# A change to a kernel

A Trainium2 kernel in raw Bass. Each change is traced through the code before it is run; then its result is given, and at the end why.

## The inputs

The reference program's inputs, by name, type and shape:

~~~text
L0_attn_x: float32 [16, 256, 128]
L0_attn_Wq: float32 [128, 128]
L0_attn_Wk: float32 [128, 128]
L0_attn_Wv: float32 [128, 128]
L0_attn_Wo: float32 [128, 128]
L0_ffn_Wr: float32 [8, 128]
L0_ffn_A: float32 [8, 64, 128]
L0_ffn_Bw: float32 [8, 128, 64]
L1_attn_Wq: float32 [128, 128]
L1_attn_Wk: float32 [128, 128]
L1_attn_Wv: float32 [128, 256]
L1_attn_Wg: float32 [128, 256]
L1_attn_Wo: float32 [256, 128]
L1_attn_gn_weight: float32 [64]
L1_ffn_Wqkv: float32 [6, 128, 3072]
L1_ffn_q_scale: float32 [6, 64]
L1_ffn_k_scale: float32 [6, 64]
L1_ffn_Wo: float32 [6, 1024, 128]
L1_ffn_ln_g: float32 [6, 128]
L1_ffn_ln_b: float32 [6, 128]
L1_ffn_W1: float32 [6, 128, 682]
L1_ffn_b1: float32 [6, 682]
L1_ffn_W2: float32 [6, 341, 128]
L1_ffn_b2: float32 [6, 128]
~~~

## The kernel

This version passes the check below. Parts that the changes do not touch are left out, as marked.

~~~python
from contextlib import ExitStack
import numpy as np
import concourse.bass as bass
from concourse import mybir
F32 = mybir.dt.float32
BF16 = mybir.dt.bfloat16
ALU = mybir.AluOpType
ACT = mybir.ActivationFunctionType
AX = mybir.AxisListType.X
P = 128
B, T, D = 16, 256, 128
PAD = 40
TILES = T // P
NEG = -1e30
EPS = 1e-5
CH = 512
NCH = B * T // CH
BEHIND = 2
PER = CH // T
# ... lines 20 to 23 left out
RH, RK, RV = 4, 32, 64
DEPTH, WH, WD, WIN = 6, 16, 64, 32
INNER = WH * WD
HALF = 8
STEPS = TILES * (WH // HALF)
NPAIR = HALF // 2
NWIN = P // WIN
MLP = 341
MC, MG = 114, 3
# ... lines 33 to 38 left out
r_weighted r_scaled r_kmasked
r_gated r_turned r_took r_wo r_added r_ready
w_shifted0 w_shifted1 w_fused w_fused_taken0 w_fused_taken1 w_qk w_q_squared w_k_squared w_k_rotated w_q_rotated w_sums w_guarded
# ... lines 42 to 48 stand in the diff
def scoped(phase):
    def run(nc, sem, *args):
        with ExitStack() as stack:
            phase(nc, sem, lambda name, shape: stack.enter_context(nc.sbuf_tensor(name, shape, F32)), *args)
    return run
def program(nc, h, out):
    def sb(name, shape):
        return nc.alloc_sbuf_tensor(name, shape, F32)
    sems = {}
    def sem(name):
        if name not in sems:
            sems[name] = nc.alloc_semaphore(name)
        return sems[name]
# ... lines 62 to 68 stand in the diff
    banks = nc.alloc_psum_tensor("banks", [P, 8, 512], F32)
    a_w = sb("a_w", [P, 4, P])
    a_hm = sb("a_hm", [P, 4])
# ... lines 72 to 85 left out
    w_qk = sb("w_qk", [P, 2 * INNER])
    w_v = sb("w_v", [P, WH // 2, P])
    w_o = sb("w_o", [P, WH // 2, P])
    w_base = sb("w_base", [P, 2 * TILES, 2 * WD])
    w_scl = sb("w_scl", [P, 2 * WD])
    w_tab = sb("w_tab", [P, 2 * TILES, 2 * WD])
    w_mask = sb("w_mask", [P, TILES, 2, P])
    m_w1 = sb("m_w1", [P, 2 * MG, MC])
    m_w2 = sb("m_w2", [MC, MG, P])
    m_col = sb("m_col", [P, 3 + 2 * MG])
    loaded = sem("loaded")
    n_loads = [0]
    with nc.Block() as block:
        @block.sync
        def _(sp):
            def load(dst, src):
# ... lines 102 to 116 left out
            sp.sem_inc(sem("m_residual"), NCH)
            sp.wait_ge(loaded, 16 * n_loads[0])
        @block.vector
        def _(dve):
# ... lines 121 to 123 left out
            nc.vector.memset(eps_col[:], EPS)
    layer_norm(nc, sem, 0, xT, norm, logv, mean_w, eps_col, banks)
    head_attention(nc, sem, xT, norm, banks, ident, a_w, a_hm, a_mask)
    layer_norm(nc, sem, 1, xT, norm, logv, mean_w, eps_col, banks)
    experts(nc, sem, xT, norm, banks, ident, e_wr, e_a, e_b, e_spread, e_before)
    layer_norm(nc, sem, 2, xT, norm, logv, mean_w, eps_col, banks)
    retention(nc, sem, xT, norm, logv, banks, ident, eps_col, r_w, r_wv, r_wg, r_wo, r_gn, r_tab, r_decay, r_hm)
    layer_norm(nc, sem, 3, xT, norm, logv, mean_w, eps_col, banks)
    kept = sb("kept", [P, B, T])
    moved = sem("moved")
# ... lines 134 to 140 stand in the diff
        def _(act):
            for b in range(0, B, PER):
# ... lines 143 to 150 stand in the diff
        def _(dve):
            for b in range(0, B, PER):
                nc.vector.tensor_tensor(kept[:, b:b + PER, :], kept[:, b:b + PER, :], xT[:, b:b + PER, PAD:PAD + T],
                                        ALU.add).then_inc(summed, 1)
        @block.sync
        def _(sp):
            for b in range(0, B, PER):
                sp.wait_ge(summed, b // PER + 1)
                sp.dma_start(out[:, b:b + PER, :], kept[:, b:b + PER, :]).then_inc(stored, 16)
            sp.wait_ge(stored, 16 * (B // PER))
def layer_norm(nc, sem, turn, xT, norm, logv, mean_w, eps_col, banks):
    mean_in, centred = sem("ln_mean"), sem("ln_centred")
    squared, var_in, logged = sem("ln_squared"), sem("ln_var"), sem("ln_logged")
    inverse, scaled = sem("ln_inverse"), sem("ln_scaled")
    done = NCH * turn
# ... lines 166 to 171 left out
    with nc.Block() as block:
        @block.tensor
        def _(pe):
            def variance(c):
                pe.wait_ge(squared, passed(done + c + 1))
                nc.tensor.matmul(banks[:, c, :], mean_w[:], chunk(logv, c), start=True, stop=True).then_inc(var_in, 1)
# ... lines 178 to 207 left out
def head_attention(nc, sem, sb, xT, norm, banks, ident, w, head_mask, mask):
# ... lines 209 to 222 left out
    S = {n: sem("a_" + n) for n in (
        "cleared xcopy proj qmasked vproj vtaken scored masked copied maxed centred0 centred1 exped turned "
        "taken valued logged inverse odone wo_done added").split()}
# ... lines 226 to 242 left out
    with nc.Block() as block:
# ... lines 244 to 249 left out
                pool.sem_inc(sem("gate"), 1)
# ... lines 251 to 268 left out
        def _(pe):
# ... lines 270 to 277 left out
                pe.sem_inc(sem("gate"), 1)
# ... lines 279 to 282 left out
            def iteration(j, k, b, n, live, more):
# ... lines 284 to 295 left out
                if live(0):
# ... lines 297 to 300 left out
                    pe.sem_inc(sem("gate"), 1)
                    for t in range(TILES):
                        for s in range(4):
                            rows = slice(32 * s, 32 * s + 32)
# ... lines 305 to 310 left out
                    pe.sem_inc(sem("gate"), 1)
                    if live(3):
                        pe.wait_ge(S["taken"], passed(n(3) * 3))
                        pe.sem_inc(sem("gate"), 1)
                    turn(0)
                    turn(1)
                if live(3):
# ... lines 318 to 322 left out
                        pe.sem_inc(sem("gate"), 1)
                        nc.tensor.matmul(banks[:, 6 + k3, :], zeros[:, 0:64].bitcast(BF16), zeros[:].bitcast(BF16),
                                         start=True, stop=False)
                    pe.sem_inc(sem("gate"), 1)
                    for t in range(TILES):
                        for add_up in range(2):
                            for s in range(4):
                                cols = slice(32 * j3, 32 * j3 + 32)
                                stationary = ones[:, cols] if add_up else v[k3][:, t, s, cols]
                                lo = T * add_up + P * t
# ... lines 333 to 339 left out
                    pe.sem_inc(sem("gate"), 1)
# ... lines 341 to 345 left out
                    pe.sem_inc(sem("gate"), 1)
# ... lines 347 to 353 left out
        def _(dve):
# ... lines 355 to 358 left out
            def add(b, k):
                dve.wait_ge(S["wo_done"], passed(b + 1))
                rows = xT[:, bass.ds(b, 1), PAD:PAD + T].rearrange("p b t -> p (b t)")
# ... lines 362 to 395 left out
        def _(act):
            nc.scalar.preload_act_table_set("natural_log_exp_and_others")
            def take_queries_keys(b, k):
                act.wait_ge(S["proj"], passed(b + 1))
                nc.scalar.activation(kT[k][:], banks[:, 7 - k, T:2 * T], ACT.Copy)
                for r in range(ROUNDS):
                    last = nc.scalar.activation(qm[k][:, r, :], banks[:, 7 - k, 0:T], ACT.Copy,
                                                scale=head_mask[:, r:r + 1])
# ... lines 404 to 410 left out
            def invert(b, k):
                act.wait_ge(S["valued"], passed(b * ROUNDS))
                nc.scalar.activation(rtotal[:], banks[:, 6 + k, T:2 * T], ACT.Ln).then_inc(S["logged"], 1)
                act.wait_ge(S["logged"], passed(b))
                nc.scalar.activation(rtotal[:], rtotal[:], ACT.Exp, scale=-1.0).then_inc(S["inverse"], 1)
# ... lines 416 to 450 left out
def experts(nc, sem, sb, xT, norm, banks, ident, wr, ea, eb, spread, before):
# ... lines 452 to 464 left out
    gated, mixed, made, applied, added = (sem("e_gated"), sem("e_mixed"), sem("e_made"), sem("e_applied"),
                                          sem("e_added"))
    steps = [0]
    with nc.Block() as block:
# ... lines 469 to 495 left out
        def _(dve):
# ... lines 497 to 520 left out
            with dve.Fori(0, B // 2) as i:
# ... lines 522 to 531 left out
                for k in range(2):
                    b = i * 2 + k
                    dve.wait_ge(applied, passed(b + 1))
                    rows = xT[:, bass.ds(b, 1), PAD:PAD + T].rearrange("p b t -> p (b t)")
# ... lines 536 to 541 left out
def retention(nc, sem, sb, xT, norm, spare, banks, ident, eps_col, w, wv, wg, wo, gn, tab, decay, head_mask):
# ... lines 543 to 553 left out
    power = sb("r_power", [P, TILES * RH])
# ... lines 555 to 557 left out
    squared, sums, ssum, inv = sem("r_squared"), sem("r_sums"), sem("r_ssum"), sem("r_inv")
    weighted, scaled = sem("r_weighted"), sem("r_scaled")
    gated, turned, took, wo_done, added = sem("r_gated"), sem("r_turned"), sem("r_took"), sem("r_wo"), sem("r_added")
    ready, kmasked = sem("r_ready"), sem("r_kmasked")
# ... lines 562 to 569 left out
    with nc.Block() as block:
# ... lines 571 to 577 left out
                    pool.sem_inc(sem("gate"), 1)
# ... lines 579 to 656 left out
        def _(dve):
            def iteration(i, k, live):
# ... lines 659 to 695 left out
                if live(2):
                    dve.wait_ge(wo_done, passed(i - 1))
                    rows = xT[:, bass.ds(i - 2, 1), PAD:PAD + T].rearrange("p b t -> p (b t)")
# ... lines 699 to 701 left out
        def _(act):
            def iteration(i, k, live):
                if live(0):
# ... lines 705 to 709 left out
                    nc.scalar.activation(v[k][:].rearrange("p t n -> p (t n)"), banks[:, 2, :], ACT.Copy)\
                        .then_inc(vgtaken, 1)
                if live(1):
                    act.wait_ge(summed, passed(i))
                    act.wait_ge(ssum, passed(i - 1))
                    nc.scalar.activation(osq[:].rearrange("p h d -> p (h d)"), banks[:, 7, :], ACT.Square)\
                        .then_inc(squared, 1)
                if live(2):
                    act.wait_ge(turned, passed(i - 1))
# ... lines 719 to 726 stand in the diff
    wvo = sb("w_vo", [P, WH, P])
    sq = sb("w_sq", [P, 2, HALF, WD])
    t1 = [sb(f"w_t1{i}", [P, 2 * HALF * WD]) for i in range(2)]
# ... lines 730 to 735 left out
    us = [sb(f"w_us{j}", [P, NWIN, 2, P]) for j in range(STEPS)]
# ... lines 737 to 744 left out
    def slot(buf, i, rows=P):
        return buf[0:rows, i * CH:(i + 1) * CH]
# ... lines 747 to 763 stand in the diff
        def one(j, seq, live, last=False):
            iteration(j, seq, lambda lag: layer * N + seq * STEPS + (j - lag + 1), live, last)
        for j in range(STEPS):
            one(j, 0, lambda lag: lag <= j)
        with eng.Fori(1, B - 1) as seq:
            for j in range(STEPS):
                one(j, seq, lambda lag: True)
        for j in range(STEPS):
# ... lines 772 to 788 left out
    with nc.Block() as block:
        @block.sync
        def _(sp):
            with sp.Fori(0, DEPTH) as layer:
                sp.wait_ge(M["residual"], finished(layer, 0))
                sp.sem_inc(sem("gate"), 1)
                sp.wait_ge(S["u_made"], passed(layer * N * 2 + N))
                sp.sem_inc(sem("gate"), 1)
                for dst, name in ((w1, "m_w1"), (w2, "m_w2"), (col, "m_col")):
                    sp.dma_start(dst[:], h[name][bass.ds(layer, 1)].squeeze(0)).then_inc(S["mlp_weights"], 16)
                sp.wait_ge(S["u_made"], passed((layer + 1) * N * 2))
                sp.sem_inc(sem("gate"), 1)
                sp.wait_ge(S["tabled"], passed(layer + 1))
                sp.sem_inc(sem("gate"), 1)
                sp.wait_ge(M["residual"], finished(layer, 2))
                sp.sem_inc(sem("gate"), 1)
                load_window_weights(sp, S["weights"], h, (layer + 1) % DEPTH, wqk, wv, wo, scl)
        @block.gpsimd
        def _(pool):
# ... lines 808 to 819 stand in the diff
                        nc.gpsimd.tensor_copy(xm[k][rows, :].rearrange("p (b t) -> p b t", b=PER),
                                              xT[rows, bass.ds(c * PER, PER), PAD - back:PAD - back + T])\
# ... lines 822 to 827 stand in the diff
                        pool.wait_ge(S[name], passed(n(0) * 2))
                        v1 = t1[j % 2][:, i * C:(i + 1) * C].rearrange("p (h s d) -> p h s d", s=2, d=WD // 2)
                        v2 = t2[j % 2][:, i * C:(i + 1) * C].rearrange("p (h s d) -> p h s d", s=2, d=WD // 2)
                        nc.gpsimd.tensor_tensor(v1, v1, v2[:, :, ::-1, :], ALU.add).then_inc(S["added"], 1)
                    if live(0):
                        add(1, "k_rotated")
                    if live(2) and j2 < 2:
# ... lines 835 to 837 left out
                        pool.sem_inc(sem("gate"), 1)
                        nc.gpsimd.tensor_copy(edge[j2][:], us[j2][:, NWIN - 1]).then_inc(S["edged"], 1)
                    if live(0):
                        add(0, "q_rotated")
                        pool.wait_ge(S["rnorm"], passed(n(0)))
                        pool.wait_ge(S["added"], passed(n(0) * 2))
                        for i in range(2):
                            v1 = t1[j % 2][:, i * C:(i + 1) * C].rearrange("p (h d) -> p h d", d=WD)
                            nc.gpsimd.tensor_tensor(v1, v1, rn[j % 2][:, i * HALF:(i + 1) * HALF].unsqueeze(2)
                                                    .broadcast_to([P, HALF, WD]), ALU.mult).then_inc(S["normed"], 1)
                    if live(2):
                        pool.wait_ge(S["inverse"], passed(n(2)))
# ... lines 850 to 859 stand in the diff
        def _(pe):
            def fuse(turn, part):
                for par in range(2):
                    if part == 1:
                        pe.wait_ge(S["fused_taken0"], passed(turn * 2 + par + 1))
                        pe.sem_inc(sem("gate"), 1)
                    rows = slice(64 * par, 64 * par + 64)
                    for g in range(NPAIR):
                        last = nc.tensor.matmul(fused_bank(par)[:, g], wv[rows, part * NPAIR + g, :],
                                                wo[rows, part * NPAIR + g, :], start=True, stop=True)
# ... lines 870 to 891 stand in the diff
                        pe.wait_ge(M["normed"], passed(done + c + 1))
                    if not early:
                        pe.wait_ge(M["made"], passed((done + c) * MG + m - 1))
                    pe.sem_inc(sem("gate"), 1)
                    for vg in range(2):
                        last = nc.tensor.matmul(banks[0:MC, pair[vg], :], w1[:, 2 * m + vg, :], nm[k],
                                                start=True, stop=True)
# ... lines 899 to 906 stand in the diff
                        last = nc.tensor.matmul(banks[:, DOWN[k], :], w2[:, m, :], hid[k][m],
                                                start=(m == 0), stop=(m == MG - 1))
                    last.then_inc(M["down"], 1)
                def iteration(j, seq, n, live, final):
                    t, hh = j // 2, j % 2
                    j1, j3 = (j - 1) % STEPS, (j - 3) % STEPS
                    x = xs[t]
                    tail = not live(0)
                    def project(i):
                        nc.tensor.matmul(banks[:, i, :], x[:], wqk[:, i * INNER + hh * C:i * INNER + (hh + 1) * C],
                                         start=True, stop=True).then_inc(S["qk"], 1)
                    def turn(i):
                        pe.wait_ge(S["normed"], passed((n(1) - 1) * 2 + i + 1))
                        pe.sem_inc(sem("gate"), 1)
                        for g in range(NPAIR):
                            lo = i * C + g * P
# ... lines 923 to 925 left out
                    def values(a):
                        if live(1) or a:
                            pe.wait_ge(S["u_taken"], passed((n(0) - 1) * 2 + a))
                        pe.sem_inc(sem("gate"), 1)
                        for w in (2 * a, 2 * a + 1):
                            lo = (w - 2 * a) * 2 * P
# ... lines 932 to 942 left out
                        pe.sem_inc(sem("gate"), 1)
# ... lines 944 to 954 left out
                            pe.wait_ge(S["residual"], passed(tiles(layer, j, seq, 4)))
                        elif hv == 0:
                            pe.wait_ge(M["residual"], finished(layer, 0))
                        pe.sem_inc(sem("gate"), 1)
# ... lines 959 to 975 left out
                    def scores():
# ... lines 977 to 980 left out
                        pe.sem_inc(sem("gate"), 1)
                        tk, hk = j1 // 2, j1 % 2
                        for par in range(2):
                            rows = slice(64 * par, 64 * par + 64)
                            bank = banks[:, 5 + par, 0:2 * P].rearrange("p (a g r) -> p g a r", a=2, r=WIN)
                            for g in range(NPAIR):
                                for w in range(NWIN):
                                    lo = tk * P + WIN * w
# ... lines 989 to 994 left out
                    if live(0):
# ... lines 996 to 1000 left out
                        if hh == 0:
                            pe.wait_ge(S[f"shifted{t}"], passed((layer * (B + 1 - t) + seq) * 2 + 2))
                        pe.sem_inc(sem("gate"), 1)
                        project(1)
                    if tail and j == 1:
                        pe.wait_ge(S["mlp_weights"], layer * 48 + 48)
                        pe.wait_ge(S["u_taken"], passed((layer + 1) * N * 2))
                        up(0, 0, 0, True)
                    if live(1):
                        if live(4):
                            pe.wait_ge(S["p_taken"], passed(n(4)))
                        elif not live(2):
                            pe.wait_ge(M["residual"], finished(layer, 0))
                        turn(0)
                    if live(0):
                        if live(1):
# ... lines 1017 to 1024 stand in the diff
                        pe.wait_ge(S["y_taken"], passed(tiles(layer, j, seq, 4)))
                        pe.sem_inc(sem("gate"), 1)
                        nc.tensor.transpose(banks[:, 7, P:2 * P], ysb[:], ident[:]).then_inc(S["y_turned"], 1)
# ... lines 1028 to 1043 stand in the diff
                        apply_probabilities()
                    if tail and j == 1:
                        pe.wait_ge(S["centred"], passed((layer + 1) * N * 2))
# ... lines 1047 to 1057 stand in the diff
                up(NCH - 1, 1, 1)
                pe.wait_ge(S["weights"], layer * 64 + 128)
                pe.sem_inc(sem("gate"), 1)
                fuse(layer + 1, 0)
                up(NCH - 1, 1, 2)
                down(NCH - 2, 0)
                fuse(layer + 1, 1)
                down(NCH - 1, 1)
# ... lines 1066 to 1071 left out
        def _(dve):
            def tables():
                nc.vector.tensor_tensor(tab[:], base[:], scl[:].unsqueeze(1).broadcast_to([P, 2 * TILES, 2 * WD]),
                                        ALU.mult).then_inc(S["tabled"], 1)
            def take_fused(turn):
                for par in range(2):
                    dve.wait_ge(S["fused"], passed(turn * 4 + 2 + par + 1))
# ... lines 1079 to 1090 stand in the diff
                                                   scalar=b1(m, 0), in1=gel[m], op0=ALU.add, op1=ALU.mult)\
                        .then_inc(M["made"], 1)
                def add_chunk(c, k):
                    dve.wait_ge(M["down"], passed(done + c + 1))
                    rows = xT[:, bass.ds(c * PER, PER), PAD:PAD + T]
                    nc.vector.scalar_tensor_tensor(
                        out=rows, in0=banks[:, DOWN[k], :].rearrange("p (b t) -> p b t", b=PER),
                        scalar=col[:, 2:3], in1=rows, op0=ALU.add, op1=ALU.add).then_inc(M["residual"], 1)
                def iteration(j, seq, n, live, final):
                    t, j2 = j // 2, (j - 2) % STEPS
                    tail = not live(0)
# ... lines 1102 to 1108 left out
                    if live(2):
                        dve.wait_ge(S["scored"], passed(n(2)))
                        score = banks[:, 5:7, 0:2 * P].rearrange("p b (a n) -> p b a n", a=2)
                        nc.vector.tensor_tensor(score, score, mask[:, j2 // 2].unsqueeze(1).broadcast_to([P, 2, 2, P]),
                                                ALU.add).then_inc(S["masked"], 1)
# ... lines 1114 to 1120 left out
                        for par in range(2):
                            nc.vector.tensor_tensor(
                                pr[j2 % 2][:, :, par * NPAIR:(par + 1) * NPAIR].rearrange("p a g r -> p g a r"),
                                heads[:, par], mx[j2 % 2][:, par * NPAIR:(par + 1) * NPAIR].unsqueeze(2).unsqueeze(3)
                                .broadcast_to([P, NPAIR, 2, WIN]), ALU.subtract).then_inc(S["centred"], 1)
                    if live(0):
                        dve.wait_ge(S["k_squared"], passed(n(0)))
                        if live(2):
                            dve.wait_ge(S["turned"], passed(n(2) * 2))
# ... lines 1130 to 1137 stand in the diff
                        rows = xT[:, bass.ds(seq - 1, 1), lo:lo + P].rearrange("p b t -> p (b t)")
                        nc.vector.tensor_tensor(rows, rows, banks[:, 7, P:2 * P], ALU.add).then_inc(S["residual"], 1)
                    if live(0):
                        nc.vector.tensor_reduce(ss[j % 2][:], sq[:].rearrange("p a h d -> p (a h) d"), AX, ALU.add)\
                            .then_inc(S["sums"], 1)
                    if live(2):
# ... lines 1144 to 1153 stand in the diff
                        hidden(0, 0, 2)
# ... lines 1155 to 1162 stand in the diff
                pairs(dve, chunk)
                hidden(NCH - 1, 1, 0)
                hidden(NCH - 1, 1, 1)
                hidden(NCH - 1, 1, 2)
                add_chunk(NCH - 2, 0)
# ... lines 1168 to 1170 left out
                add_chunk(NCH - 1, 1)
# ... lines 1172 to 1177 left out
        def _(act):
            def take_fused(turn):
                for par in range(2):
                    act.wait_ge(S["fused"], passed(turn * 4 + par + 1))
                    nc.scalar.activation(fused_weights(par, 0), fused_bank(par), ACT.Copy).then_inc(S["fused_taken0"], 1)
# ... lines 1183 to 1198 stand in the diff
                        act.wait_ge(M["made"], passed((done + c - 1) * MG + m + 1))
                    nc.scalar.activation(gel[m], banks[0:MC, UP[(k + m) % 2][1], :], ACT.Gelu, bias=b1(m, 1))\
                        .then_inc(M["gelued"], 1)
                def shift(t, seq):
                    src = xT[:, bass.ds(seq, 1), :].rearrange("p b t -> p (b t)")
                    lo = PAD + t * P
# ... lines 1205 to 1216 stand in the diff
                    def values(a):
                        act.wait_ge(S["u_made"], passed((n(0) - 1) * 2 + a + 1))
                        if a == 1 and j < 2 and live(4):
                            act.wait_ge(S["edged"], passed(layer * 2 * B + seq * 2 + j - 1))
                        nc.scalar.activation(us[j][:, 2 * a:2 * a + 2].rearrange("p w a n -> p (w a n)"),
                                             banks[:, 2, :], ACT.Copy).then_inc(S["u_taken"], 1)
# ... lines 1223 to 1236 left out
                    def take_keys():
                        hk, lo = j1 % 2, WIN + (j1 // 2) * P
                        act.wait_ge(S["turned"], passed(n(1) * 2))
                        nc.scalar.activation(kT[:, hk * NPAIR:(hk + 1) * NPAIR, lo:lo + P],
                                             banks[:, 4, :].rearrange("p (g k) -> p g k", k=P), ACT.Copy)\
                            .then_inc(S["k_turned"], 1)
                    def take_probabilities():
                        act.wait_ge(S["p_turned"], passed(n(3)))
                        nc.scalar.activation(prT[:].rearrange("p g q -> p (g q)"), banks[:, 3, :], ACT.Copy)\
                            .then_inc(S["p_taken"], 1)
                    def exponential():
# ... lines 1248 to 1270 stand in the diff
                        act.wait_ge(S["guarded"], passed(n(0)))
                        nc.scalar.activation(lg[:], lg[:], ACT.Ln, scale=65536.0, bias=floor[:, 1:2])\
                            .then_inc(S["logged"], 1)
                        act.wait_ge(S["logged"], passed(n(0)))
                        nc.scalar.activation(rn[j % 2][:], lg[:], ACT.Exp, scale=-0.5).then_inc(S["rnorm"], 1)
                    if live(2):
                        act.wait_ge(S["totalled"], passed(n(2)))
                        nc.scalar.activation(tot[j2 % 2][:], tot[j2 % 2][:], ACT.Ln).then_inc(S["total_logged"], 1)
                        act.wait_ge(S["total_logged"], passed(n(2)))
                        nc.scalar.activation(rl[j2 % 2][:], tot[j2 % 2][:], ACT.Exp, scale=-1.0).then_inc(S["inverse"], 1)
                    if live(0) and j % 2 == 0:
                        if live(1):
                            act.wait_ge(S["u_made"], passed(n(1) * 2))
                        if live(STEPS):
                            act.wait_ge(M["residual"], finished(layer, 0))
                        if j == 0:
# ... lines 1287 to 1306 stand in the diff
                        gelu(0, 0, 2, True)
                act.wait_ge(S["ready"], passed(3))
                act.wait_ge(M["residual"], passed(layer * NCH + 1))
# ... lines 1310 to 1320 stand in the diff
                take_fused(layer + 1)
                gelu(NCH - 1, 1, 2)
# ... lines 1323 to 1325 left out
def load_window_weights(sp, weights, h, layer, wqk, wv, wo, scl):
    def of(name):
        return h[name][bass.ds(layer, 1)] if not isinstance(layer, int) else h[name][layer:layer + 1]
    sp.dma_start(wqk[:], of("w_qk").squeeze(0)).then_inc(weights, 16)
    sp.dma_start(wv[:], of("w_v").squeeze(0)).then_inc(weights, 16)
    sp.dma_start(wo[:], of("w_o").squeeze(0)).then_inc(weights, 16)
    sp.dma_start(scl[:], of("w_scl").broadcast_to([P, 2 * WD])).then_inc(weights, 16)
def arranged(x, **w):
# ... lines 1334 to 1356 left out
    both = np.stack([cos, sin], 1)
# ... lines 1358 to 1366 left out
    power = ((pos - T // 2) / f(WIN // 2)).astype(f)
    scale = ((half + f(0.4 * WD)) / f(1.4 * WD)).astype(f)[None] ** power[:, None]
    cos, sin = np.cos(ang), np.sin(ang)
    tab = np.stack([np.stack([np.concatenate([cos * m, cos * m], 1) for m in (scale * f(8 * 256), 256 / scale)], 1),
# ... lines 1371 to 1386 left out
    t["m_w1"] = groups(h["L1_ffn_W1"])
    w2 = h["L1_ffn_W2"]
    w2 = np.concatenate([w2, np.zeros((DEPTH, MG * MC - MLP, D), w2.dtype)], 1)
# ... lines 1390 to 1405 left out
~~~

## The check

Each version is built for the chip and then run in the instruction-level simulator with its race detector on. The run must end, and the outputs must be finite and agree with the reference within bounds. A version can fail by a data race, a semaphore race, a deadlock, NaN or inf, wrong values, a read of memory that it has not written, or a refusal by the build. The simulator fills memory that was never written with NaN and refuses most reads of bytes that still belong to an earlier tile.

## Change 1, to the kernel above

~~~diff
--- before.py
+++ after.py
@@ -42,7 +42,7 @@
 w_logged w_rnorm w_added w_normed w_turned w_q_turned w_k_turned w_u_made w_u_taken w_edged w_scored w_masked w_maxed
 w_centred w_exped w_totalled w_total_logged w_inverse w_weighted w_p_turned w_p_taken w_valued w_y_taken w_y_turned w_residual
 w_ready w_tabled
-m_early m_shifted m_centred m_squared m_var m_logged m_inverse m_scaled m_normed m_up m_gelued m_made m_down m_residual
+m_shifted m_xturned m_binned m_merged m_varied m_inverse m_applied m_nturned m_normed m_up m_gelued m_made m_down m_residual
 """.split()
 def passed(count):
     return count + 1
@@ -62,7 +62,6 @@
     xT = sb("xT", [P, B + 1, PAD + T])
     ident = sb("ident", [P, P])
     mean_w = sb("mean_w", [P, P])
-    centre_w = sb("centre_w", [P, P])
     norm = sb("norm", [P, B * T])
     logv = sb("logv", [P, B * T])
     eps_col = sb("eps_col", [P, 1])
@@ -134,7 +133,6 @@
     with nc.Block() as block:
         @block.vector
         def _(dve):
-            nc.vector.tensor_tensor(centre_w[:], ident[:], mean_w[:], ALU.subtract)
             for b in range(0, B, PER):
                 nc.vector.tensor_copy(kept[:, b:b + PER, :], xT[:, b:b + PER, PAD:PAD + T]).then_inc(moved, 1)
         @block.scalar
@@ -143,8 +141,7 @@
                 act.wait_ge(moved, b // PER + 1)
                 nc.scalar.activation(xT[:, b:b + PER, PAD:PAD + T],
                                      norm[:, b * T:(b + PER) * T].rearrange("p (b t) -> p b t", b=PER), ACT.Copy)
-    layers(nc, sem, h, xT, norm, logv, banks, ident, mean_w, centre_w, eps_col, w_qk, w_v, w_o, w_base, w_scl, w_tab,
-           w_mask, m_w1, m_w2, m_col)
+    layers(nc, sem, h, xT, norm, logv, banks, ident, w_qk, w_v, w_o, w_base, w_scl, w_tab, w_mask, m_w1, m_w2, m_col)
     stored, summed = sem("stored"), sem("summed")
     with nc.Block() as block:
         @block.vector
@@ -719,8 +716,7 @@
                     nc.scalar.activation(oT[:].rearrange("p c t -> p (c t)"), banks[:, 0, :], ACT.Copy).then_inc(took, 1)
             pipeline(act, iteration)
 @scoped
-def layers(nc, sem, sb, h, xT, spare0, spare1, banks, ident, mean_w, centre_w, eps_col, wqk, wv, wo, base, scl, tab,
-           mask, w1, w2, col):
+def layers(nc, sem, sb, h, xT, spare0, spare1, banks, ident, wqk, wv, wo, base, scl, tab, mask, w1, w2, col):
     N = B * STEPS
     LAG = 4
     xs = [sb(f"w_xs{t}", [P, P]) for t in range(TILES)]
@@ -747,17 +743,23 @@
     xm = [slot(spare0, k) for k in range(2)]
     hid = [[slot(spare0, 2 + k * MG + m, MC) for m in range(MG)] for k in range(2)]
     gel = [slot(spare1, m, MC) for m in range(MG)]
-    squares, logs, scales = (slot(spare1, MG + i) for i in range(3))
+    turned_back = slot(spare1, MG)
+    bins = sb("m_bins", [P, PER * TILES, 6])
+    moments = sb("m_moments", [P, PER * TILES, 2])
+    spread = sb("m_spread", [P, PER * TILES])
+    inverse = sb("m_inverse_std", [P, PER * TILES])
+    power = sb("m_power", [P, PER * TILES])
     nm = [slot(spare1, MG + 3 + k) for k in range(2)]
     S = {n: sem("w_" + n) for n in (
         "weights mlp_weights shifted0 shifted1 fused fused_taken0 fused_taken1 qk q_squared k_squared k_rotated q_rotated sums "
         "guarded logged rnorm added normed turned q_turned k_turned u_made u_taken edged scored masked maxed centred "
         "exped totalled total_logged inverse weighted p_turned p_taken valued y_taken y_turned residual ready tabled").split()}
     M = {n: sem("m_" + n) for n in (
-        "early shifted centred squared var logged inverse scaled normed up gelued made down residual").split()}
+        "shifted xturned binned merged varied inverse applied nturned normed up gelued made down residual").split()}
     C = HALF * WD
     UP = ((2, 4), (5, 6))
-    XC, VAR, DOWN = 0, 1, (3, 7)
+    TM, FM, DOWN = 0, 1, (3, 7)
+    TOKENS = PER * TILES
     def tiles(layer, j, seq, lag):
         return layer * TILES * B + seq * TILES + (j - lag + 1) // 2
     def pipeline(eng, layer, iteration):
@@ -808,12 +810,13 @@
             nc.gpsimd.memset(kT[:, :, 0:WIN], 0.0).then_inc(S["ready"], 1)
             nc.gpsimd.memset(floor[:, 0:1], -1e-24).then_inc(S["ready"], 1)
             nc.gpsimd.memset(floor[:, 1:2], 65536.0 * 1e-24).then_inc(S["ready"], 1)
-            pool.wait_ge(S["ready"], passed(3))
+            nc.gpsimd.memset(power[:], -0.5).then_inc(S["ready"], 1)
+            pool.wait_ge(S["ready"], passed(4))
             pool.sem_inc(sem("gate"), 1)
             def one_layer(layer):
                 def shift_chunk(c, k):
                     pool.wait_ge(S["residual"], passed(layer * B * TILES + 2 * TILES * (c + 1)))
-                    pool.wait_ge(M["centred"], passed(layer * NCH + c - 1))
+                    pool.wait_ge(M["xturned"], passed(layer * NCH + c - 1))
                     pool.sem_inc(sem("gate"), 1)
                     made = (layer * (NCH - 2) + c - 2) * 2
                     for rows, back in ((slice(0, 64), 0), (slice(64, P), 1)):
@@ -822,6 +825,10 @@
                             .then_inc(M["shifted"], 1)
                         pool.wait_ge(M["shifted"], passed(made + 1 + back))
                         pool.sem_inc(sem("gate"), 1)
+                def invert(c):
+                    pool.wait_ge(M["varied"], passed(layer * NCH + c + 1))
+                    pool.sem_inc(sem("gate"), 1)
+                    nc.gpsimd.tensor_tensor(inverse[:], spread[:], power[:], ALU.pow).then_inc(M["inverse"], 1)
                 def iteration(j, seq, n, live, final):
                     j2 = (j - 2) % STEPS
                     def add(i, name):
@@ -850,10 +857,13 @@
                         p = pr[j % 2]
                         nc.gpsimd.tensor_tensor(p[:], p[:], rl[j % 2][:].unsqueeze(1).unsqueeze(3)
                                                 .broadcast_to([P, 2, HALF, WIN]), ALU.mult).then_inc(S["weighted"], 1)
+                    if not live(0) and j < 2:
+                        invert(j)
                 pipeline(pool, layer, iteration)
                 with pool.Fori(1, NCH // 2) as i:
                     for k in range(2):
                         shift_chunk(i * 2 + k, k)
+                        invert(i * 2 + k)
             with pool.Fori(0, DEPTH) as layer:
                 one_layer(layer)
         @block.tensor
@@ -870,22 +880,36 @@
                     last.then_inc(S["fused"], 1)
             def one_layer(layer):
                 done = layer * NCH
-                def centre(c, k, early=False):
-                    if early:
-                        pe.wait_ge(M["early"], passed((layer * 2 + c) * 2 + 2))
-                    else:
-                        pe.wait_ge(M["shifted"], passed((layer * (NCH - 2) + c - 2) * 2 + 2))
-                    if early and c == 0:
+                def turn_early(c):
+                    pe.wait_ge(S["residual"], passed(layer * B * TILES + PER * TILES * (c + 1)))
+                    if c == 0:
                         pe.wait_ge(S["k_rotated"], passed((layer + 1) * N * 2))
                         pe.wait_ge(S["q_rotated"], passed((layer + 1) * N * 2))
                     else:
-                        pe.wait_ge(M["scaled"], passed(done + c))
+                        pe.wait_ge(M["applied"], passed(done + c))
                     pe.sem_inc(sem("gate"), 1)
-                    nc.tensor.matmul(banks[:, XC, :], centre_w[:], xm[k], start=True, stop=True).then_inc(M["centred"], 1)
-                def variance(c):
-                    pe.wait_ge(M["squared"], passed(done + c + 1))
+                    for i in range(TOKENS):
+                        lo = PAD + i % TILES * P
+                        for rows, back in ((slice(0, 64), 0), (slice(64, P), 1)):
+                            last = nc.tensor.transpose(banks[:, TM, i * P + back * 64:i * P + back * 64 + 64],
+                                                       xT[rows, c * PER + i // TILES, lo - back:lo - back + P],
+                                                       ident[rows, rows])
+                    last.then_inc(M["xturned"], 1)
+                def turn_stream(c, k):
+                    pe.wait_ge(M["shifted"], passed((layer * (NCH - 2) + c - 2) * 2 + 2))
+                    pe.wait_ge(M["applied"], passed(done + c))
                     pe.sem_inc(sem("gate"), 1)
-                    nc.tensor.matmul(banks[:, VAR, :], mean_w[:], squares, start=True, stop=True).then_inc(M["var"], 1)
+                    for i in range(TOKENS):
+                        last = nc.tensor.transpose(banks[:, TM, i * P:(i + 1) * P], xm[k][:, i * P:(i + 1) * P], ident[:])
+                    last.then_inc(M["xturned"], 1)
+                def turn_back(c):
+                    pe.wait_ge(M["normed"], passed(done + c))
+                    pe.wait_ge(M["applied"], passed(done + c + 1))
+                    pe.sem_inc(sem("gate"), 1)
+                    for i in range(TOKENS):
+                        last = nc.tensor.transpose(banks[:, FM, i * P:(i + 1) * P], turned_back[:, i * P:(i + 1) * P],
+                                                   ident[:])
+                    last.then_inc(M["nturned"], 1)
                 def up(c, k, m, early=False):
                     pair = UP[(k + m) % 2]
                     if m == 0:
@@ -899,8 +923,6 @@
                     last.then_inc(M["up"], 1)
                 def down(c, k):
                     pe.wait_ge(M["residual"], finished(layer, c - 1))
-                    if k == 1:
-                        pe.wait_ge(S["residual"], passed((layer + 1) * B * TILES))
                     for m in range(MG):
                         pe.wait_ge(M["made"], passed((done + c) * MG + m + 1))
                         pe.sem_inc(sem("gate"), 1)
@@ -1017,8 +1039,6 @@
                             pe.wait_ge(S["q_rotated"], passed((n(0) - 1) * 2))
                         pe.sem_inc(sem("gate"), 1)
                         project(0)
-                    if tail and j == 0:
-                        variance(0)
                     if live(1):
                         turn(1)
                     if live(4) and j % 2 == 1:
@@ -1028,16 +1048,18 @@
                     if live(3):
                         turn_probabilities()
                     if tail and j == 1:
-                        centre(1, 1, True)
+                        turn_early(1)
                     if tail and j == 2:
-                        variance(1)
+                        turn_back(1)
                         up(0, 0, 2)
                     if live(0):
                         values(0)
                     if live(1):
                         scores()
                     if final and j == STEPS - 1:
-                        centre(0, 0, True)
+                        turn_early(0)
+                    if tail and j == 0:
+                        turn_back(0)
                     if live(0):
                         values(1)
                     if live(3):
@@ -1047,11 +1069,11 @@
                         up(0, 0, 1, True)
                 pipeline(pe, layer, iteration)
                 def chunk(c, k):
-                    centre(c + 1, 1 - k)
+                    turn_stream(c + 1, 1 - k)
                     up(c, k, 0)
-                    variance(c + 1)
                     up(c, k, 1)
                     up(c, k, 2)
+                    turn_back(c + 1)
                     down(c - 1, 1 - k)
                 pairs(pe, chunk)
                 up(NCH - 1, 1, 0)
@@ -1079,12 +1101,22 @@
                     nc.vector.tensor_copy(fused_weights(par, 1), fused_bank(par)).then_inc(S["fused_taken1"], 1)
             def one_layer(layer):
                 done = layer * NCH
-                def normalise(c, k):
+                def measure(c):
+                    dve.wait_ge(M["xturned"], passed(done + c + 1))
+                    for i in range(TOKENS):
+                        nc.vector.bn_stats(bins[:, i, :], banks[:, TM, i * P:(i + 1) * P]).then_inc(M["binned"], 1)
+                    dve.wait_ge(M["binned"], passed((done + c + 1) * TOKENS))
+                    for i in range(TOKENS):
+                        nc.vector.bn_aggr(moments[:, i, :], bins[:, i, :]).then_inc(M["merged"], 1)
+                    dve.wait_ge(M["merged"], passed((done + c + 1) * TOKENS))
+                    nc.vector.tensor_scalar(spread[:], moments[:, :, 1], EPS, None, ALU.add).then_inc(M["varied"], 1)
+                def apply(c):
                     dve.wait_ge(M["inverse"], passed(done + c + 1))
-                    nc.vector.tensor_tensor(nm[k], banks[:, XC, :], scales, ALU.mult).then_inc(M["scaled"], 1)
-                    dve.wait_ge(M["scaled"], passed(done + c + 1))
-                    nc.vector.tensor_scalar(nm[k], nm[k], col[:, 0:1], col[:, 1:2], ALU.mult, ALU.add)\
-                        .then_inc(M["normed"], 1)
+                    dve.wait_ge(M["nturned"], passed(done + c))
+                    for i in range(TOKENS):
+                        last = nc.vector.tensor_scalar(turned_back[:, i * P:(i + 1) * P], banks[:, TM, i * P:(i + 1) * P],
+                                                       moments[:, i, 0:1], inverse[:, i:i + 1], ALU.subtract, ALU.mult)
+                    last.then_inc(M["applied"], 1)
                 def hidden(c, k, m):
                     dve.wait_ge(M["gelued"], passed((done + c) * MG + m + 1))
                     nc.vector.scalar_tensor_tensor(out=hid[k][m], in0=banks[0:MC, UP[(k + m) % 2][0], :],
@@ -1130,8 +1162,10 @@
                         rotate(1, "k_rotated")
                         dve.wait_ge(S["q_squared"], passed(n(0)))
                         rotate(0, "q_rotated")
+                    if tail and j == 0:
+                        apply(0)
                     if tail and j == 2:
-                        normalise(1, 1)
+                        apply(1)
                     if live(4) and j % 2 == 1:
                         dve.wait_ge(S["y_turned"], passed(tiles(layer, j, seq, 4)))
                         lo = PAD + (j // 2) * P
@@ -1144,10 +1178,10 @@
                         dve.wait_ge(S["exped"], passed(n(2)))
                         nc.vector.tensor_reduce(tot[j2 % 2][:], pr[j2 % 2][:].rearrange("p a h r -> p h a r"),
                                                 mybir.AxisListType.XY, ALU.add).then_inc(S["totalled"], 1)
-                    if tail and j == 0:
-                        dve.wait_ge(S["mlp_weights"], layer * 48 + 48)
-                        normalise(0, 0)
+                    if final and j == STEPS - 1:
+                        measure(0)
                     if tail and j == 1:
+                        measure(1)
                         hidden(0, 0, 0)
                         hidden(0, 0, 1)
                     if tail and j == 3:
@@ -1155,8 +1189,9 @@
                 dve.wait_ge(S["tabled"], passed(layer + 1))
                 pipeline(dve, layer, iteration)
                 def chunk(c, k):
+                    measure(c + 1)
                     hidden(c, k, 0)
-                    normalise(c + 1, 1 - k)
+                    apply(c + 1)
                     hidden(c, k, 1)
                     hidden(c, k, 2)
                     add_chunk(c - 1, 1 - k)
@@ -1183,16 +1218,10 @@
             def one_layer(layer):
                 done = layer * NCH
                 nc.scalar.preload_act_table_set("natural_log_exp_and_others")
-                def square(c):
-                    act.wait_ge(M["centred"], passed(done + c + 1))
-                    nc.scalar.activation(squares, banks[:, XC, :], ACT.Square).then_inc(M["squared"], 1)
-                def invert(c, load=True):
-                    if load:
-                        nc.scalar.preload_act_table_set("natural_log_exp_and_others")
-                    act.wait_ge(M["var"], passed(done + c + 1))
-                    nc.scalar.activation(logs, banks[:, VAR, :], ACT.Ln, bias=eps_col[:]).then_inc(M["logged"], 1)
-                    act.wait_ge(M["logged"], passed(done + c + 1))
-                    nc.scalar.activation(scales, logs, ACT.Exp, scale=-0.5).then_inc(M["inverse"], 1)
+                def finish(c, k):
+                    act.wait_ge(M["nturned"], passed(done + c + 1))
+                    nc.scalar.activation(nm[k], banks[:, FM, :], ACT.Identity, scale=col[:, 0:1], bias=col[:, 1:2])\
+                        .then_inc(M["normed"], 1)
                 def gelu(c, k, m, early=False):
                     act.wait_ge(M["up"], passed((done + c) * MG + m + 1))
                     if not early:
@@ -1205,12 +1234,6 @@
                     for rows, back in ((slice(0, 64), 0), (slice(64, P), 1)):
                         nc.scalar.activation(xs[t][rows, :], src[rows, lo - back:lo - back + P], ACT.Copy)\
                             .then_inc(S[f"shifted{t}"], 1)
-                def shift_chunk(c):
-                    act.wait_ge(S["residual"], passed(layer * B * TILES + 2 * TILES * (c + 1)))
-                    for rows, back in ((slice(0, 64), 0), (slice(64, P), 1)):
-                        nc.scalar.activation(xm[c][rows, :].rearrange("p (b t) -> p b t", b=PER),
-                                             xT[rows, c * PER:(c + 1) * PER, PAD - back:PAD - back + T], ACT.Copy)\
-                            .then_inc(M["early"], 1)
                 def iteration(j, seq, n, live, final):
                     j1, j2 = (j - 1) % STEPS, (j - 2) % STEPS
                     tail = not live(0)
@@ -1248,23 +1271,14 @@
                         act.wait_ge(S["centred"], passed(n(2) * 2))
                         p = pr[j2 % 2][:].rearrange("p a h r -> p (a h r)")
                         nc.scalar.activation(p, p, ACT.Exp).then_inc(S["exped"], 1)
-                    if tail:
-                        if live(2):
-                            exponential()
-                        if j == 0:
-                            invert(0, False)
-                        if live(1):
-                            take_keys()
-                        if live(3):
-                            take_probabilities()
-                    else:
-                        if live(1):
-                            take_keys()
-                        if live(3):
-                            take_probabilities()
+                    if live(1):
+                        take_keys()
+                    if live(3):
+                        take_probabilities()
+                    if live(0):
                         values(0)
-                        if live(2):
-                            exponential()
+                    if live(2):
+                        exponential()
                     if live(0):
                         act.wait_ge(S["sums"], passed(n(0)))
                         nc.scalar.activation(lg[:], ss[j % 2][:], ACT.Relu, bias=floor[:, 0:1]).then_inc(S["guarded"], 1)
@@ -1287,20 +1301,17 @@
                             shift(1, seq)
                         else:
                             shift(0, seq + 1)
-                    if final and j in (1, 2):
-                        shift_chunk(j - 1)
-                    if final and j == STEPS - 1:
-                        square(0)
                     if live(0):
                         values(1)
+                    if tail and j == 0:
+                        act.wait_ge(S["mlp_weights"], layer * 48 + 48)
+                        finish(0, 0)
                     if tail and j == 2:
-                        invert(1)
+                        finish(1, 1)
                     if live(3) and j % 2 == 0:
                         act.wait_ge(S["valued"], passed(n(3)))
                         nc.scalar.activation(ysb[:], banks[:, 7, 0:P], ACT.Copy).then_inc(S["y_taken"], 1)
                     if tail and j == 1:
-                        square(1)
-                        act.wait_ge(S["mlp_weights"], layer * 48 + 48)
                         gelu(0, 0, 0, True)
                         gelu(0, 0, 1, True)
                     if tail and j == 3:
@@ -1310,11 +1321,10 @@
                 shift(0, 0)
                 pipeline(act, layer, iteration)
                 def chunk(c, k):
-                    square(c + 1)
                     gelu(c, k, 0)
-                    invert(c + 1)
                     gelu(c, k, 1)
                     gelu(c, k, 2)
+                    finish(c + 1, 1 - k)
                 pairs(act, chunk)
                 gelu(NCH - 1, 1, 0)
                 gelu(NCH - 1, 1, 1)
~~~

### Trace

1. Hunks in the diff's order.
- Names: `m_early`, `m_centred`, `m_squared`, `m_var`, `m_logged` and `m_scaled` go. `m_xturned`, `m_binned`, `m_merged`, `m_varied`, `m_applied` and `m_nturned` arrive.
- `centre_w` goes, with its writer and its arguments.
- `layers`: slot MG of `spare1` becomes `turned_back`; new `m_bins`, `m_moments`, `m_spread`, `m_inverse_std`, `m_power`; `TM, FM = 0, 1`; `TOKENS = 4`.
- gpsimd: a `power` memset, `shift_chunk` waiting on `xturned`, `invert(c)`, called in the tail for j < 2 and in the chunk loop.
- tensor: `turn_early`, `turn_stream` and `turn_back` replace `centre` and `variance`; one wait leaves `down`.
- vector: `measure` and `apply` replace `normalise`, with new places in the iteration.
- scalar: `finish` replaces `square` and `invert`; `shift_chunk` goes; the tail order is simplified.

2. Operands. `bn_stats` reads [P, 128] of PSUM bank 0 on the Vector engine and writes 6 floats in `bins`. `bn_aggr` gives 2 values, of which `moments[:, :, 1]` is the variance. `tensor_scalar` takes `moments[:, i, 0:1]` and `inverse[:, i:i + 1]`, both fp32 [P, 1], the same dtype as the Trainium skill's VectorE page requires of two pointer scalars. Gpsimd's `pow` reads only SBUF. Whether that engine accepts `pow` the Trainium skill does not say.

3. First writers. `power` is written by memset, and `passed(4)` covers four `ready` increments. `spread` is written in `measure` ahead of `varied`, which `invert` awaits. `inverse` is then awaited by `apply`. `col` is read in `finish`, first behind `act.wait_ge(S["mlp_weights"], layer * 48 + 48)`. The names `eps_col` and `mean_w` leave the arguments together with their uses. The fresh buffers come to 24 + 8 + 4 + 4 + 4 floats, which is small, and `centre_w` gives back 512 bytes.

4. `turn_early(0)` runs at `final and j == STEPS - 1`. It awaits `k_rotated` and `q_rotated` at (layer+1)·N·2, so banks 0 and 1 are no longer needed by `project`. Vector issues both rotations of j = 7 before its new `measure(0)` at the end of that iteration, so `measure(0)` can get `xturned`. That pair closes.

5. Inside `turn_early` each token group makes two transposes, with `rows` 0–63 and `rows` 64–127. Each has K = 64 and writes `banks[:, TM, ...]` on all 128 partitions. Is that one bank from two row tiles? Yes: the first sits at row 0 of the array and the second at row 64, with no wait between. The Trainium skill's PSUM page says different row tiles may not access one bank at the same time and that software must synchronise them. The printed code elsewhere gives each half its own bank, as in `fused_bank(par)` and `banks[:, 5 + par, ...]`. This is a possible bank conflict, depending on overlap and on whether the checker models two writes of one engine. It stays open as a second candidate.

6. Tail j = 0 on Vector. The printed order is: `dve.wait_ge(S["scored"], passed(n(2)))`, `masked`, `centred`; then `if tail and j == 0: apply(0)`; then, further down, `if live(2):` with `dve.wait_ge(S["exped"], passed(n(2)))` and the reduce that ends `.then_inc(S["totalled"], 1)`. Is `live(2)` true here? The lines that call the tail are left out, but PE at tail j = 1 awaits `S["centred"], passed((layer + 1) * N * 2)`, the count after the last job. At lag 2, job 7 of the last sequence falls in tail j = 1, so job 6 falls in tail j = 0. `live(2)` holds at j = 0.

7. What does `apply(0)` need? It opens with `dve.wait_ge(M["inverse"], passed(done + c + 1))`. In layer 0 that is passed(1) = 2. Earlier waits such as `squared` at `passed(done + c + 1)` imply a seed of 1, so one real increment is required. Only `invert` increments `M["inverse"]`, and for c = 0 only `if not live(0) and j < 2: invert(j)` at j = 0.

8. What precedes that on gpsimd? In the same iteration, immediately above, `if live(2): pool.wait_ge(S["inverse"], passed(n(2)))` and the `weighted` multiply. With n(2) = layer·N + seq·8 + (0 − 2 + 1), this is the count after job 6; N = 128 and the tail seq 16 give n(2) = 127 in layer 0. The target is 128, and after job 5 the semaphore holds 127. It cannot be met early.

9. Who raises `S["inverse"]` for job 6? Scalar, at tail j = 0: `act.wait_ge(S["totalled"], passed(n(2)))`, then Ln, then Exp with `.then_inc(S["inverse"], 1)`. `exponential()` is satisfied earlier, since `centred` comes before `apply(0)` on Vector. The next wait, `totalled` at n(2) = 127, is not: its 127th increment is the reduce that Vector issues after `apply(0)`.

10. The cycle: Vector's `apply(0)` awaits gpsimd's `invert(0)`; gpsimd awaits Scalar's `S["inverse"]` for job 6; Scalar awaits Vector's `totalled` for job 6; that reduce stands behind `apply(0)` on Vector's queue. The PSUM page states that the ScalarE, VectorE and GpSimdE queues are strict FIFO, so no later instruction can overtake. The removed code had `normalise(0, 0)` below the `totalled` reduce, and its inverse was made on Scalar rather than gpsimd.

11. Does the second tail use share this? `apply(1)` is at j = 2, and `invert(1)` at j = 1 on gpsimd. Vector's j = 1 issues `totalled` for job 7 before `measure(1)`, and `live(2)` is false at j = 2, so that place would be free. In the chunk loop gpsimd runs `shift_chunk(c)` and then `invert(c)`, while Vector runs `measure(c)` and later `apply(c)`; no loop of that kind appears. The fault sits at j = 0 alone.

12. The remaining removal, `down`'s wait on `S["residual"]` for k = 1, protected bank 7. `turn_early(1)` awaits only the second chunk's residual, but by the chunk loop `turn_stream` follows `shift_chunk`, whose `residual` wait covers later chunks. The hang prevents that point from being reached in any case.

13. Weighing. The wait cycle of step 10 is closed on every schedule, in layer 0, at the first tail step. The row-tile overlap in step 5 is met a little earlier, in the last live step, but is only possible, so it ranks second. The forecast is that Vector, gpsimd and Scalar stop on one another at tail j = 0 and the run never ends.

Verdict before the run: it deadlocks (chance of passing: 3 in 100).

### Result

The version failed with a data race.

~~~text
PsumBankConflict: PSUM bank conflict (core 0): PE WRITE(banks) and the earlier PE WRITE(banks) both use PSUM bank 0, partitions 0-31, and nothing orders them: the earlier instruction is PE instruction #7949 and engine PE is only synchronized with PE instructions through #7903. PSUM collision: two Tensor Engine matmuls from different row tiles (stationary operands at SBUF partitions 0 and 64, tiling mode 64x128) write the same PSUM bank quadrant (partitions 0-127 and 0-127) without ordering. The PE array runs different row tiles of one tiling mode concurrently; on trn2 this is NRT error 1004 (PSUM_COLLISION) at 4 or more fp32 columns per matmul and silently wrong sums at 1-2 columns.
Prior Instruction I-5558 :  PE Matmult out=[dt.float32@banks_set:[[4096, 128], [1, 64]]] in=[dt.float32@ident_set:[[128, 64], [1, 64]], dt.float32@xT_set+40:[[5032, 64], [1, 128]]] start_tensor_calc=True stop_tensor_calc=True is_transpose=True tile_size=(64, 128) tile_position=(0, 0) 
Current Instruction I-5559 :  PE Matmult out=[dt.float32@banks_set+64:[[4096, 128], [1, 64]]] in=[dt.float32@ident_set+8256:[[128, 64], [1, 64]], dt.float32@xT_set+322087:[[5032, 64], [1, 128]]] start_tensor_calc=True stop_tensor_calc=True is_transpose=True tile_size=(64, 128) tile_position=(64, 0) 
~~~

## Trying a fix

Step 5 found it: I-5558 and I-5559 are `turn_early`'s `rows` halves, stationary at partitions 0 and 64, both writing bank `TM`. The repair tried here completes one half before the other starts; grouping halves needs one wait. Step 10's cycle remains, so `apply(0)` is moved below `totalled`.

~~~diff
--- before.py
+++ after.py
@@ -43,5 +43,5 @@
 w_centred w_exped w_totalled w_total_logged w_inverse w_weighted w_p_turned w_p_taken w_valued w_y_taken w_y_turned w_residual
 w_ready w_tabled
-m_shifted m_xturned m_binned m_merged m_varied m_inverse m_applied m_nturned m_normed m_up m_gelued m_made m_down m_residual
+m_shifted m_halved m_xturned m_binned m_merged m_varied m_inverse m_applied m_nturned m_normed m_up m_gelued m_made m_down m_residual
 """.split()
 def passed(count):
@@ -756,5 +756,5 @@
         "exped totalled total_logged inverse weighted p_turned p_taken valued y_taken y_turned residual ready tabled").split()}
     M = {n: sem("m_" + n) for n in (
-        "shifted xturned binned merged varied inverse applied nturned normed up gelued made down residual").split()}
+        "shifted halved xturned binned merged varied inverse applied nturned normed up gelued made down residual").split()}
     C = HALF * WD
     UP = ((2, 4), (5, 6))
@@ -889,11 +889,14 @@
                         pe.wait_ge(M["applied"], passed(done + c))
                     pe.sem_inc(sem("gate"), 1)
-                    for i in range(TOKENS):
-                        lo = PAD + i % TILES * P
-                        for rows, back in ((slice(0, 64), 0), (slice(64, P), 1)):
+                    for rows, back in ((slice(0, 64), 0), (slice(64, P), 1)):
+                        if back == 1:
+                            pe.wait_ge(M["halved"], passed(layer * 2 + c + 1))
+                            pe.sem_inc(sem("gate"), 1)
+                        for i in range(TOKENS):
+                            lo = PAD + i % TILES * P
                             last = nc.tensor.transpose(banks[:, TM, i * P + back * 64:i * P + back * 64 + 64],
                                                        xT[rows, c * PER + i // TILES, lo - back:lo - back + P],
                                                        ident[rows, rows])
-                    last.then_inc(M["xturned"], 1)
+                        last.then_inc(M["xturned" if back == 1 else "halved"], 1)
                 def turn_stream(c, k):
                     pe.wait_ge(M["shifted"], passed((layer * (NCH - 2) + c - 2) * 2 + 2))
@@ -1163,6 +1166,4 @@
                         dve.wait_ge(S["q_squared"], passed(n(0)))
                         rotate(0, "q_rotated")
-                    if tail and j == 0:
-                        apply(0)
                     if tail and j == 2:
                         apply(1)
@@ -1179,4 +1180,6 @@
                         nc.vector.tensor_reduce(tot[j2 % 2][:], pr[j2 % 2][:].rearrange("p a h r -> p h a r"),
                                                 mybir.AxisListType.XY, ALU.add).then_inc(S["totalled"], 1)
+                    if tail and j == 0:
+                        apply(0)
                     if final and j == STEPS - 1:
                         measure(0)
~~~

Four transposes from partitions 0–63 finish before the four from 64–127 start, in both calls; `xturned` still rises once per chunk. With `totalled` issued before `apply(0)`, Scalar, gpsimd and Vector can proceed in turn. The new semaphore joins the name list that likely seeds every count, and rises twice a layer, so its wait is `passed(layer * 2 + c + 1)`. A remaining risk is an ordering fault in left-out lines or a numerical bound; passing is more likely than not. Chance of passing: 77 in 100.

The patched version passed the check.

The pass confirms both mends together: the two halves are now ordered, and tail j = 0 gets past `apply(0)`. Neither was run alone, and the patched version was not run on a chip. The patch cures the bank fault and gives up the overlap of the two row tiles; Vector's `apply(0)` stays, only later. Ordering the halves is one repair, not the only one: halves that write different banks would need no wait between them. The forecast guessed at left-out lines for the seeding of every count; the run agrees with it.

## Why change 1 failed

The PSUM page and the message give the deciding rule: different row tiles of one tiling mode must not write one bank × quadrant unordered. Disjoint columns do not help. The removed `centre` made one matmul over the whole of `xm[k]`, so no second row tile existed. For the hang, a wait must not stand ahead of the instruction that its own increment depends on; `normalise(0, 0)` stood below `totalled`.

A chip is harmed too: at 64 fp32 columns per transpose the PSUM page gives error 1004 for such writes when they collide.

The trace in hindsight. Step 5 reached the pair and quoted its destination, then left it open, "depending on overlap and on whether the checker models two writes of one engine". The loop prints no wait, and the PSUM page says such writes raise the error; step 13 itself places them earlier than the hang. Ranking them second was the error.

The hang of steps 6 to 10 follows from the printed order, but the first run stopped before reaching it.

The step and job numbers and the counts in steps 4, 6 and 8 to 11 were wrong. STEPS is 2·(16 // 8) = 4, so N = 64, the last live step is j = 3, n(2) is 63 at tail j = 0 in layer 0 (taking seq as 16), and the jobs meant are 2 and 3. The cycle is unaffected.

Step 12's reason is incomplete: `2 * TILES * (c + 1)` reaches B·TILES = 32 only at c = 7. The patched version still omits the wait in `down`, and it passed.

To carry over. When a change splits one full-height matmul or transpose into row tiles, here operands starting at partitions 0 and 64, check that no two row tiles of one tiling mode write the same PSUM bank × quadrant without a wait for the first one's completion or an explicit drain between them; disjoint columns and PE program order are not enough.
